# A change to a kernel

A Trainium2 kernel in raw Bass. Each change is traced through the code before it is run; then its result is given, and at the end why.

## The inputs

From the reference program:

~~~python
kernel_name = 'mk_xattn_seq_d1_seqx_r4_8f152c'
~~~

The reference program's inputs, by name, type and shape:

~~~text
x: float32 [8, 512, 256]
ctx_1024: float32 [8, 512, 256]
L0_xattn_scorer_logits: float32 [1, 512]
L0_xattn_ln1_g: float32 [256]
L0_xattn_ln1_b: float32 [256]
L0_xattn_c_attn_w: float32 [256, 768]
L0_xattn_c_attn_b: float32 [768]
L0_xattn_attn_proj_w: float32 [256, 256]
L0_xattn_attn_proj_b: float32 [256]
L0_xattn_lnx_g: float32 [256]
L0_xattn_lnx_b: float32 [256]
L0_xattn_q_attn_w: float32 [256, 256]
L0_xattn_q_attn_b: float32 [256]
L0_xattn_x_kv_w: float32 [256, 512]
L0_xattn_x_kv_b: float32 [512]
L0_xattn_x_proj_w: float32 [256, 256]
L0_xattn_x_proj_b: float32 [256]
L0_xattn_ln2_g: float32 [256]
L0_xattn_ln2_b: float32 [256]
L0_xattn_fc_w: float32 [256, 1024]
L0_xattn_fc_b: float32 [1024]
L0_xattn_mlp_proj_w: float32 [1024, 256]
L0_xattn_mlp_proj_b: float32 [256]
~~~

## The kernel

This version passes the check below. Parts that the changes do not touch are left out, as marked.

~~~python
from contextlib import ExitStack
import numpy as np
import concourse.bass as bass
from concourse import mybir
F32 = mybir.dt.float32
BF16 = mybir.dt.bfloat16
ACT = mybir.ActivationFunctionType
ALU = mybir.AluOpType
AX = mybir.AxisListType
P = 128
NB, T, H = 8, 512, 256
NH = 16
HD = H // NH
INNER = 4 * H
EPS = 1e-5
SCALE = HD ** -0.5
TB = T // P
HC = H // P
FC = INNER // P
GH = 4
NG = NH // GH
HP = NH // HC
VW = HD + 1
VROW = NH * VW + (32 - VW)
NEG = -3.0e38
STACK = 6 * HD
LAST = {"self": 0, "cross": 2}
KMAX = {"self": STACK, "cross": STACK + 3}
KALL = {kind: KMAX[kind] + 2 for kind in KMAX}
PARTS = {"q": (0, 1, 0, 1, 2, 0), "k": (0, 0, 1, 1, 0, 2)}
PAIRS = FC // 2
GELU_CUBIC = 0.044715
TP = 2
COLS = {}
# ... lines 35 to 37 left out
NCOL = sum(n for _, n in COLS.values())
ROWS = ("v1", "proj1", "v2", "proj2", "mlp")
TILES = 3
GT = GH * TILES
BEATS = NG * GT
LEAD = GT + 6
PV_AT, ON_AT, MT_AFTER = {4: (0, 1), 7: (2, 3)}, 10, 2
BEAT = ("M", "S", "PV", "MT", "ON", "plan")
MAX_BANKS, EXP_BANKS = 3, 2
PLAN = {
    "X": """0:dq2 9:dk2 1:L1 2:ma.3 4:m.3 8:v2.0 9:v2.1 11:t1.0 12:ta2.0 13:ta2.1 14:t1.1 15:p2.0
            17:p2.1 18:R2 19:q1.0 22:q1.1 24:k1.0 26:k1.1 26:t2.0 27:t2.1 31:f.0 33:u.0 33:f.1 35:u.1
            35:f.2 36:G.0 38:y.0 38:u.2 38:f.3 39:R3 41:u.3 41:f.4 42:G.1 43:u.4 43:f.5 44:y.1 46:u.5
            46:f.6 46:G.2""",
    "Y": """0:dq1 9:dk1 0:u.6 0:y.2 0:f.7 0:dR 2:u.7 3:G.3 5:y.3 4:R1 8:v1.0 8:v1.1 11:tc.0 12:ta1.0
            14:tc.1 14:ta1.1 16:p1.0 17:p1.1 20:k2.0 21:k2.1 22:ma.0 24:m.0 26:tx.0 27:tx.1 29:q2.0
            32:q2.1 35:ma.1 37:m.1 43:ma.2 45:m.2""",
}
UNUSUAL = {
    ("Y", 0): """0:dq1 0:dk1 0:dR 8:v1.0 9:v1.1""",
    ("X", 1): """0:tc.0< 0:tc.1< 0:R1< 0:ta1.0< 2:ta1.1< 4:p1.0< 5:p1.1< 7:k2.0< 9:k2.1< 12:v2.0 14:v2.1
            16:tx.0< 17:tx.1< 19:q2.0< 21:q2.1< 21:dq2 21:dk2 20:L1 22:R2 27:t1.0 28:t1.1 30:q1.0
            33:q1.1 36:k1.0 39:k1.1""",
    ("X", NB): """0:dq2 0:dk2 2:ma.3 4:m.3 8:v2.0 9:v2.1 12:ta2.0 13:ta2.1 15:p2.0 17:p2.1 18:R2 34:t2.0
            35:t2.1 37:f.0 39:u.0 39:f.1 42:u.1 42:f.2 42:G.0 45:y.0 45:u.2 45:f.3 46:R3""",
    ("Y", NB): """0:u.3 0:f.4 1:G.1 3:y.1 4:u.4 4:f.5 7:u.5 7:f.6 8:G.2 9:u.6 9:f.7 10:y.2 10:u.7 11:G.3
            11:y.3 13:ma.0 15:m.0 19:ma.1 21:m.1 25:ma.2 27:m.2 31:ma.3 33:m.3""",
    ("X", NB + 1): """12:ta2.0 12:ta2.1 12:p2.0 12:p2.1 12:t2.0 12:t2.1 12:f.0 12:f.1 12:u.0 12:u.1 12:f.2 12:G.0
            12:R3 12:u.2 12:f.3 12:y.0 12:u.3 12:G.1 12:f.4 12:u.4 12:y.1 12:f.5 12:u.5 12:G.2 12:f.6
            12:y.2 12:u.6 12:f.7 12:u.7""",
    ("Y", NB + 1): """0:G.3 0:y.3 0:ma.0 0:m.0 0:ma.1 0:m.1 0:ma.2 0:m.2 0:ma.3 2:m.3""",
}
OFFSET = {"L1": 1, "t1": 1, "q1": 1, "k1": 1, "v1": 1, "dq1": 1, "dk1": 1,
          "tc": 0, "k2": 0, "ta1": 0, "dR": 0, "R1": 0, "p1": 0, "tx": 0, "q2": 0,
          "v2": -1, "R2": -1, "R3": -2, "dq2": -1, "dk2": -1,
          "ta2": -2, "p2": -2, "t2": -2, "f": -2, "u": -2, "G": -2, "y": -2, "ma": -2, "m": -2}
FIRST, END = -1, NB + 2
def planned(slot, like, i):
    beats = [[] for _ in range(BEATS)]
    for word in UNUSUAL.get((slot, like), PLAN[slot]).split():
        beat, _, names = word.partition(":")
        for name in names.split(","):
            off = -1 if name.endswith("<") else 0
            name, _, part = name.rstrip("<").partition(".")
            off += OFFSET[name]
            if name in ("ma", "m") and part == "3" and slot == "X":
                off -= 1
            if 0 <= like + off < NB:
                beats[int(beat)].append((name, int(part or 0), like + off, i + off))
    return beats
def other(name):
    return name[0] + ("2" if name[1] == "1" else "1")
class Attn:
    def __init__(self, kind, like, i):
        off = 0 if kind == "self" else -1
        self.kind, self.like, self.b = kind, like + off, i + off
        if kind == "self":
            self.n = 0 if self.like == 0 else 2 * self.b - 1
        else:
            self.n = 2 * NB - 1 if self.like == NB - 1 else 2 * self.b + 2
def attention_of(slot, like, i):
    if slot == "X":
        return Attn("self", like, i) if 0 <= like < NB else None
    return Attn("cross", like, i) if 1 <= like <= NB else None
def items(like, i):
    slots = [("Y", like - 1, i - 1), ("X", like, i), ("Y", like, i), ("X", like + 1, i + 1)]
    around = [attention_of(*s) for s in slots]
    for s, slot in ((1, "X"), (2, "Y")):
        def fixed(name, position, part=None):
            at, tile = around[s + position // BEATS], position % BEATS
            if at is not None:
                yield name, tile if part is None else part, at.like, at.b, at, tile // GT
        plan = planned(slot, like, i)
        for beat in range(BEATS):
            for what in BEAT:
                if what in "MS":
                    yield from fixed(what, beat + (LEAD if what == "M" else 0))
                elif what == "PV" and beat % GT in PV_AT:
                    for kb in PV_AT[beat % GT]:
                        yield from fixed("PV", beat - beat % GT - GT, kb)
                elif what == "MT" and (beat + LEAD) % GT == MT_AFTER - 1:
                    yield from fixed("MT", beat + LEAD - GT)
                elif what == "ON" and beat % GT == ON_AT:
                    yield from fixed("ON", beat - GT)
                elif what == "plan":
                    for name, part, blike, b in plan[beat]:
                        yield name, part, blike, b, None, None
def is_dense(name):
    return name not in ("M", "S", "PV", "R1", "R2", "R3", "L1", "u", "G", "y", "ma", "dR", "dq1", "dk1", "dq2", "dk2")
# ... lines 127 to 134 left out
    def __init__(self, like):
        self.like, self.within = like, {}
    def after(self, name, part):
        for key in (name, f"{name}.{part}"):
            self.within[key] = self.within.get(key, 0) + 1
    def __call__(self, name):
        return STARTED[self.like].get(name, 0) + self.within.get(name, 0)
def ordered(like, i):
    seen = Seen(like)
    for item in items(like, i):
        yield item, seen
        seen.after(item[0], item[1])
MAX_TILES = ((3,), (2,), (1, 0))
EXP_TILES = ((0,), (1,), (2, 3))
def widths(kind):
    return [min(T, P * (q + 1) + LAST[kind]) for q in range(TB)]
def block_kernel(nc, x, ctx, logits, w_qkv, w_proj1, w_q2, w_kv2, w_proj2, w_fc, w_mlp, cols, rows, out):
    with ExitStack() as stack:
        def sb(name, shape, dt=F32):
            return stack.enter_context(nc.sbuf_tensor(name, shape, dt))
        def sem(name):
            return stack.enter_context(nc.semaphore(name))
        max_scores = stack.enter_context(nc.psum_tensor("max_scores", [P, MAX_BANKS, T], F32))
        scores = stack.enter_context(nc.psum_tensor("scores", [P, EXP_BANKS, T], F32))
        pv_out = stack.enter_context(nc.psum_tensor("pv_out", [P, T], F32))
        dense = stack.enter_context(nc.psum_tensor("dense", [P, 2, T], F32))
# ... lines 161 to 184 left out
        key_parts = inner[0:1, 3:5, :].bitcast(BF16).rearrange("p a (b t) -> p (a b) t", t=T)
        signs_both = inner[0:3, 5, :].bitcast(BF16)
        signs = {"minus": signs_both[:, 0:T], "plus": signs_both[:, T:2 * T]}
        parts = {s: sb(f"parts_{s}", [P, 3, HC, T], BF16) for s in "qk"}
        rest = {s: sb(f"rest_{s}", [P, HC, T]) for s in "qk"}
        gelu_temp = [normed[:].rearrange("p t h -> p (t h)").rearrange("p (c t) -> p c t", t=T), rest["q"][:], rest["k"][:]]
        gelu_temp.append(gelu_temp[0])
        q_stack = {k: sb(f"q_stack_{k}", [KALL[k], NH, T], BF16) for k in KALL}
        k_stack = {k: sb(f"k_stack_{k}", [KALL[k], NH, T], BF16) for k in KALL}
        v_ones = {k: sb(f"v_ones_{k}", [P, TB, VROW]) for k in KALL}
        row_max = sb("row_max", [P, 2, GH * TB])
        max_parts = sb("max_parts", [P, P], BF16)
        max_rows = sb("max_rows", [2 * GH * TB, P], BF16)
        WMAX = sum(widths("cross"))
# ... lines 199 to 210 left out
        consts_pool = sem("consts_pool")
        consts_dve = sem("consts_dve")
        const_rows_loaded = sem("const_rows_loaded")
        bias_rows_loaded = sem("bias_rows_loaded")
        x_loaded = sem("x_loaded")
        ctx_loaded = sem("ctx_loaded")
        resid_loaded = sem("resid_loaded")
        out_stored = sem("out_stored")
        stack_loaded = {n: sem(f"{n}_stacked") for n in ("q1", "k1", "q2", "k2")}
        max_loaded = sem("max_loaded")
        dense_made = sem("dense_made")
        max_scores_made = sem("max_scores_made")
        max_scores_read = sem("max_scores_read")
        scores_made = sem("scores_made")
# ... lines 225 to 233 left out
        turned = {n: sem(f"{n}_turned") for n in ("t1", "tc", "tx", "t2", "ta1", "ta2")}
# ... lines 235 to 238 left out
        v_ready = {n: sem(f"{n}_ready") for n in ("v1", "v2")}
        sum_ready = {n: sem(f"{n}_sum") for n in ("p1", "p2")}
# ... lines 241 to 246 left out
        resid_ready = {n: sem(f"{n}_added") for n in ("R1", "R2", "R3")}
        stats_ready = {n: sem(f"stats_{n}") for n in ("t1", "tx", "t2")}
        aggr_ready = {n: sem(f"aggr_{n}") for n in ("t1", "tx", "t2")}
        norm_step = {n: sem(f"norm_step_{n}") for n in ("t1", "tx", "t2")}
        norm_ready = {n: sem(f"norm_{n}") for n in ("t1", "tx", "t2")}
        gates_passed = sem("gates_passed")
        block = stack.enter_context(nc.Block())
        def wait(eng, sem_, value):
            if not (isinstance(value, int) and value <= 0):
                eng.wait_ge(sem_, value)
        def gate(eng, sem_, value):
            eng.wait_ge(sem_, value)
            eng.sem_inc(gates_passed, 1)
        def iterations(eng, body, after_first=None):
            for like in range(FIRST, END):
                body(like, like)
                if like == FIRST and after_first:
                    after_first()
# ... lines 265 to 281 left out
        def mask_of(kind, q):
            return mask[kind][:, 0:widths(kind)[q] - P * q]
        def prob_cols(kind):
            at, found = 0, []
            for k in range(TB):
                w = widths(kind)[TB - 1 - k]
                found.append((at, T - w, w))
                at += w
            return found
        @block.sync
        def _(sp):
            sp.dma_start(x_in[:], x[0].rearrange("(t p) h -> p t h", p=P)).then_inc(x_loaded, 16)
            sp.dma_start(col[:], cols).then_inc(params_loaded, 16)
            sp.dma_start(qkv_w[:], w_qkv.rearrange("(c p) n -> p c n", p=P)).then_inc(qkv_loaded, 16)
            sp.dma_start(row[:], rows.partition_broadcast(P)).then_inc(params_loaded, 16)
            sp.dma_start(key_bias[:], logits).then_inc(params_loaded, 16)
            for dst, src in ((proj1_w, w_proj1), (kv2_w, w_kv2), (q2_w, w_q2), (proj2_w, w_proj2),
                             (fc_w, w_fc), (mlp_w, w_mlp)):
                sp.dma_start(dst[:], src.rearrange("(c p) n -> p c n", p=P)).then_inc(weights_loaded, 16)
            sp.wait_ge(consts_pool, POOL_CONSTS)
            for dst, src in ((k_stack["self"][KMAX["self"]:KALL["self"], :, :], signs["minus"][0:2, :]),
                             (k_stack["cross"][KMAX["cross"]:KALL["cross"], :, :], signs["minus"][0:2, :]),
                             (q_stack["cross"][STACK:KMAX["cross"], :, :], signs["plus"][:])):
                sp.dma_start(dst, src.unsqueeze(1).to_broadcast([src.shape[0], NH, T])
                             ).then_inc(const_rows_loaded, 16)
            def key_bias_rows():
                sp.wait_ge(consts_dve, DVE_CONSTS)
                for r in range(3):
                    sp.dma_start(k_stack["cross"][STACK + r:STACK + r + 1, :, :],
                                 key_parts[0:1, r:r + 1, :].to_broadcast([1, NH, T])).then_inc(bias_rows_loaded, 16)
            def body(like, i):
                for (name, part, blike, b, at, g), seen in ordered(like, i):
                    if name == "dR":
                        wait(sp, resid_ready["R2"], seen("R2"))
                        sp.dma_start(hidden1[:], x[b].rearrange("(t p) h -> p t h", p=P)).then_inc(resid_loaded, 16)
                    if name == "tc" and part == HC - 1 and blike < NB - 1:
                        wait(sp, turned["tc"], (b + 1) * HC)
                        if blike + 2 < NB:
                            sp.dma_start(x_in[:], x[b + 2].rearrange("(t p) h -> p t h", p=P)).then_inc(x_loaded, 16)
                        else:
                            sp.dma_start(x_in[:], ctx[NB - 1].rearrange("(t p) h -> p t h", p=P)).then_inc(ctx_loaded, 16)
                    if name == "t1" and part == HC - 1:
                        wait(sp, turned["t1"], (b + 1) * HC)
                        if blike > 0:
                            sp.dma_start(x_in[:], ctx[b - 1].rearrange("(t p) h -> p t h", p=P)).then_inc(ctx_loaded, 16)
                        else:
                            sp.dma_start(x_in[:], x[1].rearrange("(t p) h -> p t h", p=P)).then_inc(x_loaded, 16)
                    if name in ("dq1", "dk1", "dq2", "dk2"):
                        name = name[1:]
                        kind = "self" if name[1] == "1" else "cross"
                        dst = (q_stack if name[0] == "q" else k_stack)[kind]
                        if kind == "cross":
                            sp.wait_ge(hi[name], (b + 1) * HC)
                        if blike > 0:
                            before = Attn(kind, blike - 1 + (kind == "cross"), b - 1 + (kind == "cross"))
                            wait(sp, scores_made, (before.n + 1) * BEATS)
                        src = parts[name[0]]
                        for p_, ready in ((0, hi), (1, mid), (2, lo)):
                            if ready is not hi or kind == "self":
                                sp.wait_ge(ready[name], (b + 1) * HC)
                            for r, which in enumerate(PARTS[name[0]]):
                                if which == p_:
                                    sp.dma_start(dst[r * HD:(r + 1) * HD, :, :],
                                                 src[:, p_].rearrange("p c t -> p (c t)")).then_inc(stack_loaded[name], 16)
                    if name == "MT":
                        sp.wait_ge(max_rows_ready, at.n * NG + g + 1)
                        sp.dma_start(q_stack[at.kind][KMAX[at.kind]:KALL[at.kind], g * GH:(g + 1) * GH, :],
                                     max_rows[:]).then_inc(max_loaded, 16)
                    if name == "m":
                        sp.wait_ge(out_ready, b * TB + part + 1)
                        sp.dma_start(out[b, part * P:(part + 1) * P, :], hidden2[:, part, :]).then_inc(out_stored, 16)
            iterations(sp, body, key_bias_rows)
            sp.wait_ge(out_stored, NB * TB * 16)
        @block.tensor
        def _(pe):
            pe.wait_ge(consts_pool, POOL_CONSTS)
            pe.wait_ge(qkv_loaded, 16)
            def turn(dst, src, part, ready=None, before=0):
                for t in range(TB):
                    if ready and part == 0:
                        pe.wait_ge(ready, before + t + 1)
                    last = pe.transpose(dst[:, t * P:(t + 1) * P], src[:, t, part * P:(part + 1) * P], ident[:])
                return last
            def by_feature(dst, w, at, src):
                for c in range(HC):
                    last = pe.matmul(dst, w[:, c, at:at + P], src[:, c, :], start=(c == 0), stop=(c == HC - 1))
                return last
            def by_token(dst, src, w, at, t, some=range(HC), chunks=HC):
                for c in some:
                    last = pe.matmul(dst, src[:, c, t * P:(t + 1) * P], w[:, c, at:at + H],
                                     start=(c == 0), stop=(c == chunks - 1))
                return last
            def body(like, i):
                k = 0
                recent = [x_ for x_ in items(like - 1, i - 1) if is_dense(x_[0])] if like > FIRST else []
                def claim():
                    if len(recent) >= 2:
                        wait(pe, *released(recent[-2]))
                    return (BEFORE[like] + k) % 2
                for item in items(like, i):
                    name, part, blike, b, at, g = item
                    if name == "M":
                        head, r = part // TILES, part % TILES
                        if part == 0:
                            n = "1" if at.kind == "self" else "2"
                            pe.wait_ge(stack_loaded["q" + n], (at.b + 1) * 6 * 16)
                            pe.wait_ge(stack_loaded["k" + n], (at.b + 1) * 6 * 16)
                            if at.kind == "self" and at.like == 0:
                                pe.wait_ge(const_rows_loaded, 3 * 16)
                                pe.wait_ge(consts_dve, 1)
                            if at.kind == "cross" and at.like == 0:
                                pe.wait_ge(bias_rows_loaded, 3 * 16)
                        rows_ = KMAX[at.kind]
                        W = widths(at.kind)
                        bank = part % MAX_BANKS
                        wait(pe, max_scores_read, at.n * BEATS + part + 1 - MAX_BANKS)
                        c0 = 0
                        for q in MAX_TILES[r]:
                            pe.matmul(max_scores[:, bank, c0:c0 + W[q]],
                                      q_stack[at.kind][0:rows_, head, q * P:(q + 1) * P],
                                      k_stack[at.kind][0:rows_, head, 0:W[q]], start=True, stop=False)
                            last = pe.matmul(max_scores[:, bank, c0 + q * P:c0 + W[q]], ident_b[:],
                                             mask_of(at.kind, q), start=False, stop=True)
                            c0 += W[q]
                        last.then_inc(max_scores_made, 1)
                    elif name == "S":
                        head, r = part // TILES, part % TILES
                        if part % GT == 0:
                            pe.wait_ge(max_loaded, (at.n * NG + g + 1) * 16)
                        rows_ = KALL[at.kind]
                        wait(pe, exp_done, at.n * BEATS + part + 1 - EXP_BANKS)
                        c0 = 0
                        for kb in EXP_TILES[r]:
                            _, q0, w = prob_cols(at.kind)[kb]
                            last = pe.matmul(scores[:, part % EXP_BANKS, c0:c0 + w],
                                             k_stack[at.kind][0:rows_, head, kb * P:(kb + 1) * P],
                                             q_stack[at.kind][0:rows_, head, q0:T], start=True, stop=True)
                            c0 += w
                        last.then_inc(scores_made, 1)
                    elif name == "PV":
                        pe.wait_ge(masked, at.n * NH * 2 + (g + 1) * GH * 2 - (TB - 1 - part))
                        if part == 0:
                            if g == 0:
                                pe.wait_ge(v_ready["v1" if at.kind == "self" else "v2"], (at.b + 1) * 2)
                        c0, q0, w = prob_cols(at.kind)[part]
                        for j in range(GH):
                            head = g * GH + j
                            last = pe.matmul(pv_out[32 * j:32 * j + 32, q0:T],
                                             v_ones[at.kind][:, part, head * VW:head * VW + 32],
                                             probs[:, head % (2 * GH), c0:c0 + w],
                                             start=(part == 0), stop=(part == TB - 1))
                        if part == TB - 1:
# ... lines 434 to 491 left out
        def _(act):
# ... lines 493 to 495 left out
            def column(name, part):
                at = COLS[name][0] + part
                return col[:, at:at + 1]
            def body(like, i):
                made = BEFORE[like]
                for (name, part, blike, b, at, g), seen in ordered(like, i):
                    if is_dense(name):
                        made = made + 1
                        d = dense[:, (BEFORE[like] + is_first[0]) % 2, :]
                        is_first[0] += 1
                    if name == "S":
                        head, r = part // TILES, part % TILES
                        if part % GT == 0:
                            wait(act, pv_done, at.n * NG + g - 1)
                        cols_ = prob_cols(at.kind)
                        c0, w = cols_[EXP_TILES[r][0]][0], sum(cols_[kb][2] for kb in EXP_TILES[r])
                        act.wait_ge(scores_made, at.n * BEATS + part + 1)
                        nc.scalar.activation(probs[:, head % (2 * GH), c0:c0 + w], scores[:, part % EXP_BANKS, 0:w],
                                             ACT.Exp, scale=SCALE).then_inc(exp_done, 1)
                    elif name == "PV" and part == TB - 1:
                        act.wait_ge(pv_done, at.n * NG + g + 1)
                        nc.scalar.copy(o_turn[:], pv_out[:]).then_inc(o_copied, 1)
                    elif name in ("t1", "tx", "t2"):
                        ln = {"t1": "ln1", "tx": "lnx", "t2": "ln2"}[name]
                        act.wait_ge(dense_made, made)
                        nc.scalar.activation((feat_a if name == "t1" else feat_b)[:, part, :], d, ACT.Identity,
                                             bias=column(ln + "_b", part), scale=column(ln + "_g", part)
                                             ).then_inc(turned[name], 1)
                    elif name in ("tc", "ta1", "ta2"):
                        act.wait_ge(dense_made, made)
                        nc.scalar.copy((feat_a if name == "tc" else feat_b)[:, part, :], d).then_inc(turned[name], 1)
                    elif name in hi:
                        if part == 0:
                            for n in "12":
                                wait(act, stack_loaded[name[0] + n], seen("d" + name[0] + n) * 96)
                        act.wait_ge(dense_made, made)
                        nc.scalar.activation(parts[name[0]][:, 0, part, :], d, ACT.Identity,
                                             bias=column(name, part)).then_inc(hi[name], 1)
                    elif name == "f":
                        act.wait_ge(dense_made, made)
                        nc.scalar.activation(inner[:, part, :], d, ACT.Identity,
                                             bias=column("fc_b", part)).then_inc(inner_ready, 1)
                        pair = part // 2
                        if part % 2 == 0:
                            wait(act, gelu_ready, b * PAIRS + (pair == 3))
                            if pair in (1, 2):
                                for n in "12":
                                    wait(act, lo["qk"[pair - 1] + n], seen("qk"[pair - 1] + n))
                        nc.scalar.activation(gelu_temp[pair][:, part % 2, :], d, ACT.Square,
                                             bias=column("fc_b", part)).then_inc(square_ready, 1)
                    elif name == "G":
                        act.wait_ge(cubic_ready, b * FC + 2 * part + 2)
                        nc.scalar.activation(gelu_temp[part], gelu_temp[part], ACT.Tanh,
                                             scale=GELU_CUBIC * (2 / np.pi) ** 0.5).then_inc(tanh_ready, 1)
            is_first = [0]
            def counted(like, i):
                is_first[0] = 0
                body(like, i)
            iterations(act, counted)
        @block.vector
        def _(dve):
            for kind in KALL:
                nc.vector.memset(v_ones[kind][:], 1.0)
            nc.vector.memset(max_parts[:], 0.0)
            dve.wait_ge(consts_pool, POOL_CONSTS)
            nc.vector.tensor_copy(ident_b[:], ident[:]).then_inc(consts_dve, 1)
            def split_key_bias():
                dve.wait_ge(params_loaded, 3 * 16)
# ... lines 564 to 575 left out
            def column(name, part):
                at = COLS[name][0] + part
                return col[:, at:at + 1]
            def bias_row(name):
                return row[:, ROWS.index(name), :]
            def statistics(name, src, b, seen):
                wait(dve, norm_step["t1"], seen("L1") * 4)
                wait(dve, norm_step["tx"], seen("p1.1") * 4)
                wait(dve, norm_step["t2"], seen("p2.1") * 4)
                for t in range(TB):
                    last = nc.vector.bn_stats(stats[:, t, :], src[:, t, :])
                last.then_inc(stats_ready[name], 1)
                gate(dve, stats_ready[name], b + 1)
                for t in range(TB):
                    last = nc.vector.bn_aggr(mean_var[:, t, :], stats[:, t, :])
                last.then_inc(aggr_ready[name], 1)
            def body(like, i):
                made, k = BEFORE[like], 0
                for (name, part, blike, b, at, g), seen in ordered(like, i):
# ... lines 595 to 601 left out
                    elif name == "M":
                        j, r = part // TILES % GH, part % TILES
                        W = widths(at.kind)
# ... lines 605 to 633 left out
                    elif name in hi:
# ... lines 635 to 641 left out
                        dve.wait_ge(remains[name], n)
                        nc.vector.tensor_copy(parts[name[0]][:, 1, part, :], rest[name[0]][:, part, :]).then_inc(mid[name], 1)
                    elif name in v_ready:
                        dve.wait_ge(dense_made, made)
                        kind = "self" if name == "v1" else "cross"
                        for t in range(2):
                            dst = v_ones[kind][:, 2 * part + t, 0:NH * VW].rearrange("p (h e) -> p h e", e=VW)[:, :, 0:HD]
                            last = nc.vector.tensor_tensor(
                                dst, d[:, t * H:(t + 1) * H].rearrange("p (h e) -> p h e", e=HD),
                                bias_row(name).rearrange("p (h e) -> p h e", e=HD), ALU.add)
# ... lines 652 to 700 left out
            def add_row(dst, src, name):
                return nc.gpsimd.tensor_tensor(dst, src, row[:, ROWS.index(name):ROWS.index(name) + 1, :]
                                               .to_broadcast([P, TB, H]), ALU.add)
# ... lines 704 to 716 left out
            def body(like, i):
                for (name, part, blike, b, at, g), seen in ordered(like, i):
                    if name == "R2":
                        pool.wait_ge(sum_ready["p1"], (b + 1) * TP)
                        wait(pool, sum_ready["p2"], seen("p2"))
                        add_row(hold[:], hidden1[:], "proj2").then_inc(resid_ready["R2"], 1)
                    elif name == "R1":
                        if blike == 0:
                            pool.wait_ge(params_loaded, 3 * 16)
                        pool.wait_ge(resid_loaded, (b + 1) * 16)
                        add_row(hidden1[:], hidden1[:], "proj1").then_inc(resid_ready["R1"], 1)
                    elif name == "L1":
                        normalise("t1", x_in, x_in, b)
                    elif name == "p1" and part == 1:
                        wait(pool, gelu_ready, seen("y"))
                        wait(pool, turned["t2"], seen("t2"))
                        normalise("tx", normed, hidden1, b)
                    elif name == "p2" and part == 1:
                        wait(pool, turned["tx"], seen("tx"))
                        normalise("t2", normed, hidden2, b)
                    elif name == "R3":
                        pool.wait_ge(norm_ready["t2"], (b + 1) * TB)
                        add_row(hidden2[:], hidden2[:], "mlp").then_inc(resid_ready["R3"], 1)
                    elif name in lo:
                        pool.wait_ge(mid[name], b * HC + part + 1)
                        nc.gpsimd.tensor_tensor(parts[name[0]][:, 2, part, :], rest[name[0]][:, part, :],
                                                parts[name[0]][:, 1, part, :], ALU.subtract).then_inc(lo[name], 1)
                    elif name == "S" and part % (2 * TILES) >= TILES:
                        gate(pool, exp_done, at.n * BEATS + part + 1)
                        s0 = (part // TILES - 1) % (2 * GH)
                        for kb in EXP_TILES[part % TILES]:
                            c0, q0, _ = prob_cols(at.kind)[kb]
                            v = probs[:, s0:s0 + 2, c0:c0 + P]
                            nc.gpsimd.affine_select(out=v, in_=v, compare_op=ALU.is_ge, fill=0.0,
                                                    base=q0 - kb * P + LAST[at.kind], pattern=[[0, 2], [1, P]],
                                                    channel_multiplier=-1).then_inc(masked, 1)
            iterations(pool, body)
DVE_CONSTS = 7
POOL_CONSTS = 9
def kernel(x, ctx_1024, L0_xattn_scorer_logits, L0_xattn_ln1_g, L0_xattn_ln1_b, L0_xattn_c_attn_w,
# ... lines 757 to 761 left out
    from concourse.bass_utils import run_bass_kernel_spmd
    def split_order(w):
        lead = w.shape[:-1]
        w = w.reshape(*lead, HP, HC, HD)
        return np.moveaxis(w, (-3, -2, -1), (-1, -3, -2)).reshape(*lead, H)
    def by_partition(v):
        return np.reshape(v, (-1, P)).T
    qkv, qkv_b = np.asarray(L0_xattn_c_attn_w), np.asarray(L0_xattn_c_attn_b)
    kv, kv_b = np.asarray(L0_xattn_x_kv_w), np.asarray(L0_xattn_x_kv_b)
    q2, q2_b = np.asarray(L0_xattn_q_attn_w), np.asarray(L0_xattn_q_attn_b)
# ... lines 772 to 788 left out
    args = [nc.dram_tensor(n, a.shape, mybir.dt.from_np(a.dtype), kind="ExternalInput").ap()
            for n, a in arrays.items()]
    args.append(nc.dram_tensor("out_y", (NB, T, H), F32, kind="ExternalOutput").ap())
# ... lines 792 to 794 left out
~~~

## The check

Each version is built for the chip and then run in the instruction-level simulator with its race detector on. The run must end, and the outputs must be finite and agree with the reference within bounds. A version can fail by a data race, a semaphore race, a deadlock, NaN or inf, wrong values, a read of memory that it has not written, or a refusal by the build. The simulator fills memory that was never written with NaN and refuses most reads of bytes that still belong to an earlier tile.

## Change 1, to the kernel above

~~~diff
--- before.py
+++ after.py
@@ -45,31 +45,40 @@
 BEAT = ("M", "S", "PV", "MT", "ON", "plan")
 MAX_BANKS, EXP_BANKS = 3, 2
 PLAN = {
-    "X": """0:dq2 9:dk2 1:L1 2:ma.3 4:m.3 8:v2.0 9:v2.1 11:t1.0 12:ta2.0 13:ta2.1 14:t1.1 15:p2.0
+    "X": """7:dq2.1< 7:dk2.1< 31:dq1.0 43:dk1.0 1:L1 2:ma.3 4:m.3 8:v2.0 9:v2.1 11:t1.0 12:ta2.0 13:ta2.1 14:t1.1 15:p2.0
             17:p2.1 18:R2 19:q1.0 22:q1.1 24:k1.0 26:k1.1 26:t2.0 27:t2.1 31:f.0 33:u.0 33:f.1 35:u.1
             35:f.2 36:G.0 38:y.0 38:u.2 38:f.3 39:R3 41:u.3 41:f.4 42:G.1 43:u.4 43:f.5 44:y.1 46:u.5
             46:f.6 46:G.2""",
-    "Y": """0:dq1 9:dk1 0:u.6 0:y.2 0:f.7 0:dR 2:u.7 3:G.3 5:y.3 4:R1 8:v1.0 8:v1.1 11:tc.0 12:ta1.0
+    "Y": """7:dq1.1 7:dk1.1 31:dk2.0 43:dq2.0 0:u.6 0:y.2 0:f.7 0:dR 2:u.7 3:G.3 5:y.3 4:R1 8:v1.0 8:v1.1 11:tc.0 12:ta1.0
             14:tc.1 14:ta1.1 16:p1.0 17:p1.1 20:k2.0 21:k2.1 22:ma.0 24:m.0 26:tx.0 27:tx.1 29:q2.0
             32:q2.1 35:ma.1 37:m.1 43:ma.2 45:m.2""",
 }
 UNUSUAL = {
-    ("Y", 0): """0:dq1 0:dk1 0:dR 8:v1.0 9:v1.1""",
-    ("X", 1): """0:tc.0< 0:tc.1< 0:R1< 0:ta1.0< 2:ta1.1< 4:p1.0< 5:p1.1< 7:k2.0< 9:k2.1< 12:v2.0 14:v2.1
-            16:tx.0< 17:tx.1< 19:q2.0< 21:q2.1< 21:dq2 21:dk2 20:L1 22:R2 27:t1.0 28:t1.1 30:q1.0
-            33:q1.1 36:k1.0 39:k1.1""",
-    ("X", NB): """0:dq2 0:dk2 2:ma.3 4:m.3 8:v2.0 9:v2.1 12:ta2.0 13:ta2.1 15:p2.0 17:p2.1 18:R2 34:t2.0
-            35:t2.1 37:f.0 39:u.0 39:f.1 42:u.1 42:f.2 42:G.0 45:y.0 45:u.2 45:f.3 46:R3""",
-    ("Y", NB): """0:u.3 0:f.4 1:G.1 3:y.1 4:u.4 4:f.5 7:u.5 7:f.6 8:G.2 9:u.6 9:f.7 10:y.2 10:u.7 11:G.3
-            11:y.3 13:ma.0 15:m.0 19:ma.1 21:m.1 25:ma.2 27:m.2 31:ma.3 33:m.3""",
-    ("X", NB + 1): """12:ta2.0 12:ta2.1 12:p2.0 12:p2.1 12:t2.0 12:t2.1 12:f.0 12:f.1 12:u.0 12:u.1 12:f.2 12:G.0
+    ("Y", -1): """0:dq1.1 0:dk1.1 8:v1.0 8:v1.1 9:L1> 10:t1.0> 11:t1.1> 13:q1.0> 14:q1.1> 33:k1.0> 35:k1.1> 36:dq1.0>
+            38:dk1.0> 38:dq1.1> 38:dk1.1>""",
+    ("X", 0): """0:dR 2:v1.0 3:v1.1 5:tc.0 6:tc.1 10:k2.0 12:k2.1 16:v2.0> 18:v2.1> 20:R1 31:dk2.0""",
+    ("Y", 0): "",
+    ("X", 1): """0:dk2.1< 1:L1 5:t1.0 7:t1.1 12:ta1.0< 13:ta1.1< 14:p1.0< 15:p1.1< 18:tx.0< 19:tx.1< 20:R2 21:q2.0<
+            22:q2.1< 23:dq2.0< 23:dq2.1< 25:k1.0 27:k1.1 31:dk1.0 34:q1.0 36:q1.1 43:dq1.0""",
+    ("X", NB - 1): """7:dq2.1< 7:dk2.1< 31:dk2.0 2:ma.3 4:m.3 8:v2.0 9:v2.1 12:ta2.0 13:ta2.1 15:p2.0 17:p2.1 18:R2 20:tc.0 21:tc.1
+            23:k2.0 25:k2.1 26:t2.0 27:t2.1 31:f.0 33:u.0 33:f.1 35:u.1 35:f.2 36:G.0 38:y.0 38:u.2 38:f.3 39:R3
+            41:u.3 41:f.4 42:G.1 43:u.4 43:f.5 44:y.1 46:u.5 46:f.6 46:G.2""",
+    ("Y", NB - 1): """0:dk2.1 0:u.6 0:y.2 0:f.7 0:dR 2:u.7 3:G.3 5:y.3 4:R1 12:ta1.0 13:ta1.1 14:p1.0 15:p1.1 18:tx.0
+            19:tx.1 21:q2.0 22:q2.1 23:dq2.0 23:dq2.1 26:ma.0 28:m.0 35:ma.1 37:m.1 38:ma.2 40:m.2""",
+    ("X", NB): "0:ma.3 0:m.3",
+    ("Y", NB): """8:v2.0 9:v2.1 12:ta2.0 13:ta2.1 15:p2.0 17:p2.1 18:R2 24:t2.0 25:t2.1 28:f.0 30:u.0 30:f.1 32:u.1
+            32:f.2 33:G.0 35:y.0 35:u.2 35:f.3 36:R3 38:u.3 38:f.4 39:G.1 40:u.4 40:f.5 41:y.1 43:u.5 43:f.6 43:G.2
+            45:u.6 45:y.2 45:f.7""",
+    ("X", NB + 1): """0:u.7< 0:G.3< 1:y.3< 3:ma.0< 3:m.0< 5:ma.1< 5:m.1< 8:ma.2< 8:m.2< 9:ma.3 9:m.3 12:ta2.0 12:ta2.1
+            12:p2.0 12:p2.1 12:t2.0 12:t2.1 12:f.0 12:f.1 12:u.0 12:u.1 12:f.2 12:G.0
             12:R3 12:u.2 12:f.3 12:y.0 12:u.3 12:G.1 12:f.4 12:u.4 12:y.1 12:f.5 12:u.5 12:G.2 12:f.6
             12:y.2 12:u.6 12:f.7 12:u.7""",
     ("Y", NB + 1): """0:G.3 0:y.3 0:ma.0 0:m.0 0:ma.1 0:m.1 0:ma.2 0:m.2 0:ma.3 2:m.3""",
 }
+EMPTY = (("Y", 0), ("X", NB))
 OFFSET = {"L1": 1, "t1": 1, "q1": 1, "k1": 1, "v1": 1, "dq1": 1, "dk1": 1,
           "tc": 0, "k2": 0, "ta1": 0, "dR": 0, "R1": 0, "p1": 0, "tx": 0, "q2": 0,
-          "v2": -1, "R2": -1, "R3": -2, "dq2": -1, "dk2": -1,
+          "v2": -1, "R2": -1, "R3": -2, "dq2": 0, "dk2": 0,
           "ta2": -2, "p2": -2, "t2": -2, "f": -2, "u": -2, "G": -2, "y": -2, "ma": -2, "m": -2}
 FIRST, END = -1, NB + 2
 def planned(slot, like, i):
@@ -77,8 +86,8 @@
     for word in UNUSUAL.get((slot, like), PLAN[slot]).split():
         beat, _, names = word.partition(":")
         for name in names.split(","):
-            off = -1 if name.endswith("<") else 0
-            name, _, part = name.rstrip("<").partition(".")
+            off = {"<": -1, ">": 1}.get(name[-1], 0)
+            name, _, part = name.rstrip("<>").partition(".")
             off += OFFSET[name]
             if name in ("ma", "m") and part == "3" and slot == "X":
                 off -= 1
@@ -99,17 +108,20 @@
     if slot == "X":
         return Attn("self", like, i) if 0 <= like < NB else None
     return Attn("cross", like, i) if 1 <= like <= NB else None
+def beside(slot, like, i, way):
+    step = way if slot == ("X" if way < 0 else "Y") else 0
+    there = ("Y" if slot == "X" else "X", like + step, i + step)
+    return beside(*there, way) if there[:2] in EMPTY else there
 def items(like, i):
-    slots = [("Y", like - 1, i - 1), ("X", like, i), ("Y", like, i), ("X", like + 1, i + 1)]
-    around = [attention_of(*s) for s in slots]
-    for s, slot in ((1, "X"), (2, "Y")):
+    for slot in "XY":
+        around = [attention_of(*at) for at in (beside(slot, like, i, -1), (slot, like, i), beside(slot, like, i, 1))]
         def fixed(name, position, part=None):
-            at, tile = around[s + position // BEATS], position % BEATS
+            at, tile = around[1 + position // BEATS], position % BEATS
             if at is not None:
                 yield name, tile if part is None else part, at.like, at.b, at, tile // GT
         plan = planned(slot, like, i)
         for beat in range(BEATS):
-            for what in BEAT:
+            for what in BEAT if (slot, like) not in EMPTY else ("plan",):
                 if what in "MS":
                     yield from fixed(what, beat + (LEAD if what == "M" else 0))
                 elif what == "PV" and beat % GT in PV_AT:
@@ -189,8 +201,8 @@
         rest = {s: sb(f"rest_{s}", [P, HC, T]) for s in "qk"}
         gelu_temp = [normed[:].rearrange("p t h -> p (t h)").rearrange("p (c t) -> p c t", t=T), rest["q"][:], rest["k"][:]]
         gelu_temp.append(gelu_temp[0])
-        q_stack = {k: sb(f"q_stack_{k}", [KALL[k], NH, T], BF16) for k in KALL}
-        k_stack = {k: sb(f"k_stack_{k}", [KALL[k], NH, T], BF16) for k in KALL}
+        q_stack = [[sb(f"q_stack_{k}{h}", [KALL["cross"], NH // 2, T], BF16) for h in range(2)] for k in range(2)]
+        k_stack = [[sb(f"k_stack_{k}{h}", [KALL["cross"], NH // 2, T], BF16) for h in range(2)] for k in range(2)]
         v_ones = {k: sb(f"v_ones_{k}", [P, TB, VROW]) for k in KALL}
         row_max = sb("row_max", [P, 2, GH * TB])
         max_parts = sb("max_parts", [P, P], BF16)
@@ -211,7 +223,7 @@
         consts_pool = sem("consts_pool")
         consts_dve = sem("consts_dve")
         const_rows_loaded = sem("const_rows_loaded")
-        bias_rows_loaded = sem("bias_rows_loaded")
+        cross_rows_loaded = sem("cross_rows_loaded")
         x_loaded = sem("x_loaded")
         ctx_loaded = sem("ctx_loaded")
         resid_loaded = sem("resid_loaded")
@@ -299,16 +311,29 @@
                              (fc_w, w_fc), (mlp_w, w_mlp)):
                 sp.dma_start(dst[:], src.rearrange("(c p) n -> p c n", p=P)).then_inc(weights_loaded, 16)
             sp.wait_ge(consts_pool, POOL_CONSTS)
-            for dst, src in ((k_stack["self"][KMAX["self"]:KALL["self"], :, :], signs["minus"][0:2, :]),
-                             (k_stack["cross"][KMAX["cross"]:KALL["cross"], :, :], signs["minus"][0:2, :]),
-                             (q_stack["cross"][STACK:KMAX["cross"], :, :], signs["plus"][:])):
-                sp.dma_start(dst, src.unsqueeze(1).to_broadcast([src.shape[0], NH, T])
-                             ).then_inc(const_rows_loaded, 16)
-            def key_bias_rows():
-                sp.wait_ge(consts_dve, DVE_CONSTS)
-                for r in range(3):
-                    sp.dma_start(k_stack["cross"][STACK + r:STACK + r + 1, :, :],
-                                 key_parts[0:1, r:r + 1, :].to_broadcast([1, NH, T])).then_inc(bias_rows_loaded, 16)
+            for turn_ in range(2):
+                for half in range(2):
+                    sp.dma_start(k_stack[turn_][half][KMAX["self"]:KALL["self"], :, :],
+                                 signs["minus"][0:2, :].unsqueeze(1).to_broadcast([2, NH // 2, T])
+                                 ).then_inc(const_rows_loaded, 16)
+            def rows_for_cross(n):
+                if n == 2:
+                    sp.wait_ge(consts_dve, DVE_CONSTS)
+                for half in range(2):
+                    queries, keys = q_stack[n % 2][half], k_stack[n % 2][half]
+                    if n == 2:
+                        for dst, src in ((keys[KMAX["cross"]:KALL["cross"], :, :], signs["minus"][0:2, :]),
+                                         (queries[STACK:KMAX["cross"], :, :], signs["plus"][:])):
+                            sp.dma_start(dst, src.unsqueeze(1).to_broadcast([src.shape[0], NH // 2, T])
+                                         ).then_inc(cross_rows_loaded, 16)
+                        for r in range(3):
+                            sp.dma_start(keys[STACK + r:STACK + r + 1, :, :],
+                                         key_parts[0:1, r:r + 1, :].to_broadcast([1, NH // 2, T])).then_inc(cross_rows_loaded, 16)
+                    elif n == 2 * NB - 1:
+                        sp.dma_start(keys[STACK:KALL["cross"], :, :], k_stack[0][half][STACK:KALL["cross"], :, :]
+                                     ).then_inc(cross_rows_loaded, 16)
+                        sp.dma_start(queries[STACK:KMAX["cross"], :, :], q_stack[0][half][STACK:KMAX["cross"], :, :]
+                                     ).then_inc(cross_rows_loaded, 16)
             def body(like, i):
                 for (name, part, blike, b, at, g), seen in ordered(like, i):
                     if name == "dR":
@@ -329,12 +354,13 @@
                     if name in ("dq1", "dk1", "dq2", "dk2"):
                         name = name[1:]
                         kind = "self" if name[1] == "1" else "cross"
-                        dst = (q_stack if name[0] == "q" else k_stack)[kind]
+                        n = Attn(kind, blike + (kind == "cross"), b + (kind == "cross")).n
+                        dst = (q_stack if name[0] == "q" else k_stack)[n % 2][part]
                         if kind == "cross":
                             sp.wait_ge(hi[name], (b + 1) * HC)
-                        if blike > 0:
-                            before = Attn(kind, blike - 1 + (kind == "cross"), b - 1 + (kind == "cross"))
-                            wait(sp, scores_made, (before.n + 1) * BEATS)
+                        wait(sp, scores_made, (n - 1) * BEATS - (BEATS // 2 if part == 0 else 0))
+                        if name == "k2" and part == 1:
+                            rows_for_cross(n)
                         src = parts[name[0]]
                         for p_, ready in ((0, hi), (1, mid), (2, lo)):
                             if ready is not hi or kind == "self":
@@ -342,15 +368,15 @@
                             for r, which in enumerate(PARTS[name[0]]):
                                 if which == p_:
                                     sp.dma_start(dst[r * HD:(r + 1) * HD, :, :],
-                                                 src[:, p_].rearrange("p c t -> p (c t)")).then_inc(stack_loaded[name], 16)
+                                                 src[part * P // 2:(part + 1) * P // 2, p_].rearrange("p c t -> p (c t)")).then_inc(stack_loaded[name], 16)
                     if name == "MT":
                         sp.wait_ge(max_rows_ready, at.n * NG + g + 1)
-                        sp.dma_start(q_stack[at.kind][KMAX[at.kind]:KALL[at.kind], g * GH:(g + 1) * GH, :],
+                        sp.dma_start(q_stack[at.n % 2][g // 2][KMAX[at.kind]:KALL[at.kind], g % 2 * GH:(g % 2 + 1) * GH, :],
                                      max_rows[:]).then_inc(max_loaded, 16)
                     if name == "m":
                         sp.wait_ge(out_ready, b * TB + part + 1)
                         sp.dma_start(out[b, part * P:(part + 1) * P, :], hidden2[:, part, :]).then_inc(out_stored, 16)
-            iterations(sp, body, key_bias_rows)
+            iterations(sp, body)
             sp.wait_ge(out_stored, NB * TB * 16)
         @block.tensor
         def _(pe):
@@ -382,15 +408,19 @@
                     name, part, blike, b, at, g = item
                     if name == "M":
                         head, r = part // TILES, part % TILES
+                        if part in (0, BEATS // 2):
+                            n = "1" if at.kind == "self" else "2"
+                            halves = 2 * at.b + (1 if part == 0 else 2)
+                            pe.wait_ge(stack_loaded["q" + n], halves * 6 * 16)
+                            pe.wait_ge(stack_loaded["k" + n], halves * 6 * 16)
                         if part == 0:
-                            n = "1" if at.kind == "self" else "2"
-                            pe.wait_ge(stack_loaded["q" + n], (at.b + 1) * 6 * 16)
-                            pe.wait_ge(stack_loaded["k" + n], (at.b + 1) * 6 * 16)
                             if at.kind == "self" and at.like == 0:
-                                pe.wait_ge(const_rows_loaded, 3 * 16)
+                                pe.wait_ge(const_rows_loaded, 4 * 16)
                                 pe.wait_ge(consts_dve, 1)
-                            if at.kind == "cross" and at.like == 0:
-                                pe.wait_ge(bias_rows_loaded, 3 * 16)
+                            if at.n in (2, 2 * NB - 1):
+                                pe.wait_ge(cross_rows_loaded, (10 if at.n == 2 else 14) * 16)
+                        half, head = head // (NH // 2), head % (NH // 2)
+                        queries, keys = q_stack[at.n % 2][half], k_stack[at.n % 2][half]
                         rows_ = KMAX[at.kind]
                         W = widths(at.kind)
                         bank = part % MAX_BANKS
@@ -398,8 +428,8 @@
                         c0 = 0
                         for q in MAX_TILES[r]:
                             pe.matmul(max_scores[:, bank, c0:c0 + W[q]],
-                                      q_stack[at.kind][0:rows_, head, q * P:(q + 1) * P],
-                                      k_stack[at.kind][0:rows_, head, 0:W[q]], start=True, stop=False)
+                                      queries[0:rows_, head, q * P:(q + 1) * P],
+                                      keys[0:rows_, head, 0:W[q]], start=True, stop=False)
                             last = pe.matmul(max_scores[:, bank, c0 + q * P:c0 + W[q]], ident_b[:],
                                              mask_of(at.kind, q), start=False, stop=True)
                             c0 += W[q]
@@ -409,13 +439,15 @@
                         if part % GT == 0:
                             pe.wait_ge(max_loaded, (at.n * NG + g + 1) * 16)
                         rows_ = KALL[at.kind]
+                        half, head = head // (NH // 2), head % (NH // 2)
+                        queries, keys = q_stack[at.n % 2][half], k_stack[at.n % 2][half]
                         wait(pe, exp_done, at.n * BEATS + part + 1 - EXP_BANKS)
                         c0 = 0
                         for kb in EXP_TILES[r]:
                             _, q0, w = prob_cols(at.kind)[kb]
                             last = pe.matmul(scores[:, part % EXP_BANKS, c0:c0 + w],
-                                             k_stack[at.kind][0:rows_, head, kb * P:(kb + 1) * P],
-                                             q_stack[at.kind][0:rows_, head, q0:T], start=True, stop=True)
+                                             keys[0:rows_, head, kb * P:(kb + 1) * P],
+                                             queries[0:rows_, head, q0:T], start=True, stop=True)
                             c0 += w
                         last.then_inc(scores_made, 1)
                     elif name == "PV":
@@ -762,8 +794,8 @@
     from concourse.bass_utils import run_bass_kernel_spmd
     def split_order(w):
         lead = w.shape[:-1]
-        w = w.reshape(*lead, HP, HC, HD)
-        return np.moveaxis(w, (-3, -2, -1), (-1, -3, -2)).reshape(*lead, H)
+        w = w.reshape(*lead, 2, HP // 2, HC, HD)
+        return np.moveaxis(w, (-4, -3, -2, -1), (-3, -1, -4, -2)).reshape(*lead, H)
     def by_partition(v):
         return np.reshape(v, (-1, P)).T
     qkv, qkv_b = np.asarray(L0_xattn_c_attn_w), np.asarray(L0_xattn_c_attn_b)
~~~

### Trace

1. The diff, hunk by hunk.
 - PLAN and UNUSUAL: loads split into halves `.0` and `.1`; new plans for the first and last slots; `EMPTY` for ("Y",0) and ("X",8); `dq2`/`dk2` OFFSET from -1 to 0.
 - `planned`: suffix `>` adds 1.
 - `beside`/`items`: neighbour slots skip the empty ones.
 - Stacks: four tensors of [KALL, 16, 512] become `q_stack[turn][half]` and `k_stack[turn][half]`, eight of [101, 8, 512].
 - `cross_rows_loaded` replaces `bias_rows_loaded`; `rows_for_cross(n)` is new.
 - SP loads: destination by `n % 2` and part, a new `scores_made` threshold, source partitions halved; MT goes by `g // 2`.
 - PE: M waits per half; M and S index half and local head.
 - Host: `split_order` permutation.

2. Attention numbers and slots. `Attn` gives self0 n=0, self b n=2b-1, cross b n=2b+2, and cross7 n=15. Slots run X0 (n=0), Y0 empty, X1 (n=1), Y1 (n=2), ..., X7 (13), Y7 (14), X8 empty, Y8 (15). `beside("X",1,..,-1)` meets ("Y",0), then steps to ("X",0); `beside("X",0,..,1)` gives ("X",1). Turn 0 holds self0 and cross0..6; turn 1 holds self1..7 and cross7. The chain is consistent.

3. Does the host order match the halved DMA? The destination walks (d, local head, t) over 16 x 8 x 512 = 65536 elements; the source walks 64 partitions x 1024. So p = half*64 + d*4 + hp and head = half*8 + hp*2 + c. The reshape gives (half, hp, c, d) and the moveaxis sends it to (c, half, d, hp), so the feature is c*128 + half*64 + d*4 + hp. These agree. Space: 4 x 16 KiB against 8 x 8 KiB per partition, unchanged.

4. Can a half be overwritten while still read? The threshold is `(n - 1) * BEATS - (BEATS // 2 if part == 0 else 0)`. For n=3 part 0 it is 72: all 48 of n=0 plus 24 of n=1, which are exactly heads 0..7 of n=1, in the same turn. For part 1 it is 96, all of n=1. M for those heads precedes their S on PE. Closed.

5. Are the cross rows in place? `rows_for_cross(2)` runs at dk2.1 (X1 beat 0) after `scores_made` >= 48, so self0 has finished with rows 96 and 97. It issues 5 DMAs per half, 10 in all, and PE waits 160 at n=2. At n=15 there are 4 more, so 224, after `scores_made` >= 672, and the source rows of turn 0 are not written again. MT for cross writes rows 99..100, above them. Before n=0, `const_rows_loaded` reaches 64 from four DMAs. Closed.

6. Can the half waits be met by the wrong loads? M part 0 of n=0 waits `stack_loaded["q1"]` >= 96. dq1.0 comes at X(-1) beat 31 (6 DMAs) and dq1.1 at Y(-1) beat 0 (6 more on the same semaphore), while M starts at Y(-1) beat 30. For n=0 the threshold is negative, so no `scores_made` wait stands between the halves; dq2.0 and dq2.1 of block 0 are also adjacent at X1 beat 23. The Trainium skill's DMA page says completion is not FIFO per issuing engine and that two DMAs in flight on one semaphore can fill each other's count. So 96 can be reached with increments of the second half. This is a real semaphore weakness; whether it is reported depends on how the run models one queue's completions. It remains open as a possible fault.

7. Are `parts` and the hi waits still right? `seen("dq1")` now counts halves and is multiplied by 96: six DMAs per half, so the count is complete. In the steady state q1 at X19 follows dq2.1 at X7, q2 at Y29 follows dq1.1 at Y7, k2 at Y20 follows dk1.1 at Y7. Closed.

8. Do the moved v items keep their neighbours? In the old code v1 of block like+1 sat at Y beat 8. The last PV of the self attention in X comes at Y beats 4 and 7 (`beat - beat % GT - GT` = -12, tile 36 of the former slot). v1's dense matmul therefore followed those PVs on PE, and the DVE write behind `dve.wait_ge(dense_made, made)` followed them too. That position was the guard; the printed v1 branch has no other wait before its write.

9. Now the first trips. Y(-1) has `8:v1.0 8:v1.1`, OFFSET 1, so block 0. X0 has `2:v1.0 3:v1.1`, no suffix, OFFSET 1, so block 1. Y0 is empty and X1 has no v1, so X0 is the only place where block 1's V is made. The target is `v_ones["self"]`, a single buffer that the diff leaves alone.

10. When does self0 read that buffer? In X0, PV at beat 4 has position -12 and `around[0]` is `attention_of("Y",-1)`, None. The first PV of n=0 is at beat 16 (tile 0, g=0), then 19, 28, 31, 40, 43, and in X1 4 and 7. Each reads `v_ones[at.kind][:, part, ...]` with kind "self". Its wait, `v_ready["v1"]` >= (0+1)*2 = 2, is already met by block 0.

11. Could PV still win against the DVE write? The DVE handles v1 at X0 beats 2 and 3. M part 23 of n=0 comes at beat 5, and its row maximum is needed for MT g=1 at beat 7. S part 12 at beat 12 waits `max_loaded` >= 32, which follows `max_rows_ready` >= 2. On PE, S part 12 precedes PV at beat 16. The Trainium skill describes the Vector engine's queue as strict FIFO, so block 1's V is in the buffer before self0's first PV, by this chain rather than by timing. All groups of n=0 multiply block 0's probabilities by block 1's values.

12. Does anything restore the values? No later v1 of block 0 is planned. The result enters ta1, p1 and block 0's residual, so out[0] is finite and wrong throughout. v2 of block 0 (`16:v2.0>`, offset 0) writes the cross buffer, which nobody reads before n=2, so that one is sound.

13. Partly left out: the head of the DVE body and the lines after the v1 write; the verdict rests on the printed branch. The half waits of step 6 need completions out of issue order to do damage, whereas the overwrite of `v_ones["self"]` follows from program order on every schedule. The forecast is finite wrong values in block 0, with a semaphore race on `stack_loaded` as the alternative first report.

Verdict before the run: it gives wrong values (chance of passing: 9 in 100).

### Result

The version failed with a semaphore race.

~~~text
SemaphoreRace: PE (I-1021) waits for semaphore $111 q1_stacked >= 96, which can be met by SP (I-71) (incremented it to 16), SP (I-72) (incremented it to 32), SP (I-73) (incremented it to 48), SP (I-75) (incremented it to 64), SP (I-76) (incremented it to 80), SP (I-78) (incremented it to 96) and also by SP (I-89) (incremented it to 112), SP (I-90) (incremented it to 128), SP (I-91) (incremented it to 144), SP (I-93) (incremented it to 160), SP (I-94) (incremented it to 176), SP (I-96) (incremented it to 192): on hardware the wait may pass after either.
~~~

## Trying a fix

Step 6 found it: the message's wait for 96 is `M` part 0 of block 0; I-71 to I-78 are `dq1.0`, I-89 to I-96 `dq1.1`. The loads need ordering between halves. Steps 9 to 12 give a second fault, the overwritten values, mended here too.

~~~diff
--- before.py
+++ after.py
@@ -57,7 +57,7 @@
     ("Y", -1): """0:dq1.1 0:dk1.1 8:v1.0 8:v1.1 9:L1> 10:t1.0> 11:t1.1> 13:q1.0> 14:q1.1> 33:k1.0> 35:k1.1> 36:dq1.0>
             38:dk1.0> 38:dq1.1> 38:dk1.1>""",
-    ("X", 0): """0:dR 2:v1.0 3:v1.1 5:tc.0 6:tc.1 10:k2.0 12:k2.1 16:v2.0> 18:v2.1> 20:R1 31:dk2.0""",
+    ("X", 0): """0:dR 2:v1.0 3:v1.1 5:tc.0 6:tc.1 10:k2.0 12:k2.1 20:R1 31:dk2.0""",
     ("Y", 0): "",
-    ("X", 1): """0:dk2.1< 1:L1 5:t1.0 7:t1.1 12:ta1.0< 13:ta1.1< 14:p1.0< 15:p1.1< 18:tx.0< 19:tx.1< 20:R2 21:q2.0<
+    ("X", 1): """0:dk2.1< 1:L1 8:v2.0 9:v2.1 10:t1.0 11:t1.1 12:ta1.0< 13:ta1.1< 14:p1.0< 15:p1.1< 18:tx.0< 19:tx.1< 20:R2 21:q2.0<
             22:q2.1< 23:dq2.0< 23:dq2.1< 25:k1.0 27:k1.1 31:dk1.0 34:q1.0 36:q1.1 43:dq1.0""",
     ("X", NB - 1): """7:dq2.1< 7:dk2.1< 31:dk2.0 2:ma.3 4:m.3 8:v2.0 9:v2.1 12:ta2.0 13:ta2.1 15:p2.0 17:p2.1 18:R2 20:tc.0 21:tc.1
@@ -360,4 +360,5 @@
                             sp.wait_ge(hi[name], (b + 1) * HC)
                         wait(sp, scores_made, (n - 1) * BEATS - (BEATS // 2 if part == 0 else 0))
+                        wait(sp, stack_loaded[name], (2 * b + part) * 6 * 16)
                         if name == "k2" and part == 1:
                             rows_for_cross(n)
@@ -460,5 +461,5 @@
                             head = g * GH + j
                             last = pe.matmul(pv_out[32 * j:32 * j + 32, q0:T],
-                                             v_ones[at.kind][:, part, head * VW:head * VW + 32],
+                                             v_ones[at.kind if at.n > 0 else "cross"][:, part, head * VW:head * VW + 32],
                                              probs[:, head % (2 * GH), c0:c0 + w],
                                              start=(part == 0), stop=(part == TB - 1))
@@ -676,5 +677,5 @@
                     elif name in v_ready:
                         dve.wait_ge(dense_made, made)
-                        kind = "self" if name == "v1" else "cross"
+                        kind = "self" if name == "v1" and blike > 0 else "cross"
                         for t in range(2):
                             dst = v_ones[kind][:, 2 * part + t, 0:NH * VW].rearrange("p (h e) -> p h e", e=VW)[:, :, 0:HD]
~~~

SP now issues each half only after every earlier half on its semaphore has landed, so later increments follow the counted ones. Block 0's values lie in the cross buffer, read last at X1 beat 7; `v2.0` follows at beat 8, and `t1.0` at 10 still follows the last reader of `feat_a`. No space is added. The added SP waits depend only on issued DMAs; left-out release counts are the main risk. Chance of passing: 77 in 100.

The patched version passed the check.

The run confirms the patched version under the check; it was not run on a chip. The SP wait cures the race but orders more than needed: the halves of one load no longer overlap, and SP holds back its later DMAs meanwhile. A semaphore for each half would not need that wait. The `v_ones` and plan hunks were not tested alone, so no run proves the second fault.

## Why change 1 failed

Among equal DMA increments, like these of 16 each, one that a wait did not count is safe only if it is ordered after that wait or after the increments counted; here neither held. The Trainium skill's DMA page gives the reason: in-flight DMAs sharing a semaphore can fill each other's count. Before the change PE waited for all six loads of a block, and the next block's waited on `scores_made`. On a chip PE could read stack rows not yet loaded (not run).

The trace in hindsight. Step 6 found the pair but left it "open as a possible fault", and step 13 ranked it below wrong values because damage needs out-of-order completions. That was the unchecked assumption: the check lists a semaphore race as a fault of its own, with no damage needed. Step 6 likewise made the report depend on how the run models completions, while the message argues from what may happen on hardware. PE reaches this wait at Y(-1) beat 30, before self0's first PV.

Step 6 names only loads of block 0: in later blocks a `scores_made` wait between halves does not show that the first half's loads landed either (not run).

Steps 9 and 10 recount correctly from the printed lines; in step 11 the link from the row maxima on the DVE to `max_rows_ready` lies in left-out lines. That second fault likely was real. The patched version lacks it, since self0's values go to the cross buffer and block 0's `v2` follows self0's last PV.

To carry over. When a wait counts only part of the increments on a semaphore, as after a batch of DMAs is split into separately awaited halves, check that each later increment it does not count is ordered after that wait or after the increments it counts. A threshold that a mix of both can reach is a semaphore race, whatever the issue order.
